# A change to a kernel

A Trainium2 kernel in raw Bass. Each change is traced through the code before it is run; then its result is given, and at the end why.

## The inputs

From the reference program:

~~~python
kernel_name = 'mk_gnn_resnorm_d1_gnn_r16_bf87d7'
_drawn_inputs = setup_inputs
def setup_inputs(seed: int=0):
    np.random.seed(seed)
    _w = jnp.asarray
    def _rec_inputs():
        import jax
        import jax.numpy as jnp
        _gk = jax.random.key(seed)
        x = 0.0002542 + 0.9999 * jax.random.normal(jax.random.fold_in(_gk, 1), (6250, 128), jnp.float32)
        src = jax.random.randint(jax.random.fold_in(_gk, 2), (100000,), 0, 6250, jnp.int32)
        dst = jnp.minimum((6250 * jax.random.uniform(jax.random.fold_in(_gk, 3), (100000,)) ** 2.0).astype(jnp.int32), 99999)
        _o = jnp.argsort(dst, stable=True)
        src = src[_o]
        dst = dst[_o]
        edge_type_4 = jax.random.randint(jax.random.fold_in(_gk, 12), (100000,), 0, 4, jnp.int32)
        return (x, src, dst, edge_type_4)
    x, src, dst, edge_type_4 = _rec_inputs()
    def _L0_gnn_setup():
        import jax, jax.numpy as jnp
        import numpy as np
        N_NODES = 6250
        N_EDGES = 40000
        D = 128
        N_REL = 4
        N_LAYERS = 3
        def _rgcn_conv(x, edge_index, edge_type, W, root, bias):
            src, dst = (edge_index[0], edge_index[1])
            x_src = x[src]
            out = x @ root + bias
            for r in range(N_REL):
                mask = (edge_type == r).astype(x.dtype)
                s = jax.ops.segment_sum(x_src * mask[:, None], dst, num_segments=N_NODES)
                c = jax.ops.segment_sum(mask, dst, num_segments=N_NODES)
                mean = s / jnp.maximum(c, 1.0)[:, None]
                out = out + mean @ W[r]
            return out
        key = jax.random.key(seed)
        k = jax.random.split(key, 6)
        edge_index = jax.random.randint(k[0], (2, N_EDGES), 0, N_NODES, dtype=jnp.int32)
        edge_type = jax.random.randint(k[1], (N_EDGES,), 0, N_REL, dtype=jnp.int32)
        x_init = jax.random.normal(k[2], (N_NODES, D), dtype=jnp.float32)
        scale = 1.0 / np.sqrt(D)
        weights = jax.random.normal(k[3], (N_LAYERS, N_REL, D, D), dtype=jnp.float32) * scale
        roots = jax.random.normal(k[4], (N_LAYERS, D, D), dtype=jnp.float32) * scale
        biases = jax.random.normal(k[5], (N_LAYERS, D), dtype=jnp.float32) * 0.01
        return {'edge_index': edge_index, 'edge_type': edge_type, 'x_init': x_init, 'weights': weights, 'roots': roots, 'biases': biases}
    _L0_gnn_all = _L0_gnn_setup()
    _L0_gnn_in = {k: v for k, v in _L0_gnn_all.items() if k in ('weights', 'roots', 'biases')}
    del _L0_gnn_all
    return {'x': x, 'src': src, 'dst': dst, 'edge_type_4': edge_type_4, 'L0_gnn_weights': _L0_gnn_in['weights'], 'L0_gnn_roots': _L0_gnn_in['roots'], 'L0_gnn_biases': _L0_gnn_in['biases']}
def setup_inputs(seed=0):
    import zlib
    import numpy as np
    out = dict(_drawn_inputs(seed))
    spreads = {}
    factors = {'L0_gnn_biases': 7.639}
    for name, (base, spread) in spreads.items():
        noise = np.random.default_rng([zlib.crc32(name.encode()), seed]).standard_normal(out[name].shape)
        drawn = base * np.exp(spread * noise) if base else spread * noise
        out[name] = jnp.asarray(drawn.astype(out[name].dtype))
    for name, factor in factors.items():
        out[name] = (out[name] * factor).astype(out[name].dtype)
    return out
~~~

## The kernel

This version passes the check below. Parts that the changes do not touch are left out, as marked.

~~~python
import math
import numpy as np
import concourse.bass as bass
import concourse.mybir as mybir
from contextlib import ExitStack
F32 = mybir.dt.float32
I32 = mybir.dt.int32
U8 = mybir.dt.uint8
BF16 = mybir.dt.bfloat16
F16 = mybir.dt.float16
F32R = mybir.dt.float32r
ALU = mybir.AluOpType
ACT = mybir.ActivationFunctionType
AX = mybir.AxisListType
P = 128
D = 128
NR = 4
# ... lines 18 to 27 left out
CH, PIECE, TAHEAD, LATER = 4, 2, 4, 2
GATHER = 1.36, 1.25
LAST = 10
class Plan:
    def __init__(self, N, E):
        self.N, self.E = N, E
# ... lines 34 to 36 left out
        self.NB = NB = -(-N // P)
        node = lambda g: N * (g / NG) ** 2
# ... lines 39 to 41 left out
        while len(self.win) < max(WINDOWS):
# ... lines 43 to 47 left out
            m = (h - g) * 512 * (P if w < DENSE else BUCKET) / N
# ... lines 49 to 54 left out
        self.D = min(DENSE, len(self.win))
        self.NK = -(-N // BUCKET)
# ... lines 57 to 59 left out
        for (_, _, c), k in zip(self.win, self.parts):
# ... lines 61 to 65 left out
        self.quads = [list(range(a, min(a + 4, self.NK))) for a in range(0, self.NK, 4)]
        self.duos = [list(range(a, min(a + 2, self.NK))) for a in range(0, self.NK, 2)]
        self.W = [min(w, len(self.win)) for w in WINDOWS]
        self.G1 = [self.win[w - 1][1] for w in self.W]
        self.sparse = [list(range(a, NG)) for a in self.G1]
        self.KH = []
        self.most = np.full(2 * NP, 2.0 * FAR, np.float32)
        for w, g in zip(self.W, self.G1):
# ... lines 74 to 82 left out
        for w, (a, b, _) in enumerate(self.win):
# ... lines 84 to 87 left out
            cur.append(w)
        self.phases.append(cur)
        self.binned = [range(self.W[li - 1] if li else 0, self.W[li]) for li in range(NL)]
# ... lines 91 to 96 stand in the diff
def odd_rows(n, kind):
    w = (n + 1) // 3
    return np.pad(np.arange(n + 1, dtype=kind).reshape(3, w), ((0, 0), (0, 1))).ravel()
def constants(N, E):
    pl = Plan(N, E)
    e = np.arange(P, dtype=np.float32)
    return {
# ... lines 104 to 110 stand in the diff
        "c_odd16": np.tile(odd_rows(NR * P, np.float16), (P, 1)),
        "c_irep": np.tile(np.repeat(np.arange(max([P] + [c * pl.NB for _, _, c in pl.win]), dtype=np.float16), 4), (P, 1)),
    }
def schedule(pl, R, first):
    land = 2.5
    NPC = len(pl.pieces)
    NX = -(-pl.NB // 4)
    layers = []
    def cost(li, it):
# ... lines 120 to 124 left out
        if it[0] == "C":
            c, m = pl.win[it[1]][2], len(pl.pieces[it[2]])
            if it[1] in pl.built[li]:
                return m * (0.44 + 0.22 * c), 0.44 * m * c, 1.0 * m
# ... lines 129 to 140 stand in the diff
        NS = len(sparse)
        ntile = [min(4, pl.NT - 4 * g) for g in sparse]
        gather = GATHER[li > 0]
# ... lines 144 to 146 left out
        arrive, eaten, items = [], [], []
# ... lines 148 to 150 left out
        if 0 in pl.binned[li]:
# ... lines 152 to 155 left out
            dense += xs + [("N", 0)]
        for w in range(pl.D, W):
            assert li
        for w in range(min(W, pl.D)):
            nxt = bins(w + 1) if w + 1 in pl.binned[li] else []
            many = len(nxt)
            for k in range(NPC):
                if li and w == 0 and k % 2 == 0:
                    dense.append(("X", li, k // 2))
                dense.append(("C", w, k))
                if k == 6 and w:
                    dense.append(("G", w - 1))
                while nxt and (many - len(nxt)) * (NPC - 6) < many * (k + 1):
                    dense.append(nxt.pop(0))
                if k == NPC - 4:
                    dense.append(("M", w))
                    if w + 1 in pl.binned[li]:
                        dense.append(("N", w + 1))
                if k == NPC - 2 and w + 1 == pl.D and w + 1 < W:
                    dense.append(("T", w + 1, 0))
            dense.append(("F", w))
        ND = len(pl.duos)
        for w in range(pl.D, W):
            nxt = bins(w + 1) if w + 1 in pl.binned[li] else []
            many = len(nxt)
            for k in range(ND):
                if k % 2 == 0 and k // 2 + 1 < len(pl.quads):
                    dense.append(("T", w, k // 2 + 1))
                elif k == ND - 1 and w + 1 < W:
                    dense.append(("T", w + 1, 0))
                dense.append(("B", w, k))
# ... lines 187 to 192 left out
                if k == ND - 3:
                    dense.append(("M", w))
                    if w + 1 in pl.binned[li]:
                        dense.append(("N", w + 1))
            dense += [("D", w, ND - 1), ("F", w)]
        dense.append(("G", W - 1))
# ... lines 199 to 204 left out
        def summed(it):
# ... lines 206 to 208 left out
            items.append(it)
# ... lines 210 to 213 left out
        def flush():
            b = batches.pop(0)
            items.append(("A", tuple(it for it, _ in b)))
            for it, _ in b:
                added[it[0] == "G"] += 1
            log.append((pe, added[0]))
        def step_pool():
# ... lines 221 to 225 left out
            if li == 0:
                before = -1 if n < first else n - first if n < first + R else n - R
# ... lines 228 to 232 left out
        while True:
# ... lines 234 to 250 left out
            more = li < NL - 1 and x_done and (done < full or (late and added[1] == W and full >= KH))
# ... lines 252 to 256 left out
            elif ready and (pe >= max(ready[0][1] + EASE, row_at + ROWS) or (over and (len(ready) > 2 or not more))):
                items.append(("E", ready.pop(0)[0]))
# ... lines 259 to 261 left out
            elif more and len(ready) < 3:
                k = done if done < full else late.pop(0)
                done += done < full
                items.append(("R", k))
                ready.append((k, pe))
            elif li == NL - 1 and x_done and done < full and (full - done >= 4 or full == pl.NB):
                take = min(4, full - done)
                items.append(("L", tuple(range(done, done + take))))
                done += take
                pe += 0.9
            elif li == NL - 1 and late and added[1] == W and full >= KH:
                items += [("L", tuple(late[a:a + 4])) for a in range(0, len(late), 4)]
                pe += 0.25 * len(late)
                late = []
            elif nx and (free or nx[0] != "G") and (nx[0] != "C" or li or n >= min(first, NS)) and (n == NS or (nx[0] == "X" and not li) or due <= pe):
# ... lines 277 to 279 left out
                else:
                    items.append(nx)
                if nx[0] == "F" and nx[1] + 1 < min(W, pl.D) and not pl.second[li][nx[1]] and not pl.second[li][nx[1] + 1]:
# ... lines 283 to 302 left out
        layers.append(items)
    return layers
def rgcn_kernel(nc, x, src, dst, typ, weights, roots, biases, c_ident, c_iota, c_tri, c_col, c_need,
                c_most, c_odd, c_odd16, c_irep, out):
    N, E = x.shape[0], src.shape[0]
    pl = Plan(N, E)
    NP, NG, NT, NB, NSL, TH = pl.NP, pl.NG, pl.NT, pl.NB, pl.NSL, pl.TH
    NT4 = NP * 8
    NW = NB * P + P
    NK = NR * N
# ... lines 313 to 320 left out
    TB = 3
# ... lines 322 to 326 left out
    W = len(pl.win)
    NCH, NPC = len(pl.chunks), len(pl.pieces)
    NX = -(-NB // 4)
    bw = [min(P, N - k * P) for k in range(NB)]
    sgroups = [(li, g) for li in range(NL) for g in pl.sparse[li]]
    sbase = [sum(len(pl.sparse[j]) for j in range(li)) for li in range(NL)]
    wbase = [sum(pl.W[:li]) for li in range(NL)]
# ... lines 334 to 336 left out
    width = [c * k for (_, _, c), k in zip(pl.win, pl.parts)]
    DN, NKB, NQD, ND = pl.D, pl.NK, len(pl.quads), len(pl.duos)
    CUT = 4 * pl.win[DN - 1][1]
# ... lines 340 to 343 left out
    acc_at, acc_of, bank_of, t_uses = {}, {}, {}, []
    banks, ends_at = 0, []
    ta = tv = tm = ny = 0
    for b in range(NX):
# ... lines 348 to 354 stand in the diff
            if it[0] == "A":
                for j, s in enumerate(it[1]):
                    bank_of[li, s] = (banks % 2, j, ends_at[banks - 2] if banks > 1 else 0)
# ... lines 358 to 361 left out
            elif it[0] == "C" and it[1] in pl.built[li]:
                for i in pl.pieces[it[2]]:
                    t_of[li, it, i] = len(t_uses)
                    ta += 1
                    t_uses.append(("s_tA", ta))
# ... lines 367 to 373 stand in the diff
                t_uses.append(("s_gv", len(duo_no)))
            elif it[0] == "M":
                t_of[li, it] = len(t_uses)
                tm += 1
                t_uses.append(("s_mb", tm))
            elif it[0] == "E":
                t_of[li, it] = len(t_uses)
                ny += 1
                t_uses.append(("s_yev", NB + ny))
            elif it[0] == "L":
                t_of[li, it] = len(t_uses)
                tv += 1
                t_uses.append(("s_tV", tv))
                lasts.append(it[1])
    def added(li, pos):
        k = layers[li][pos][1]
        if k < pl.KH[li]:
            return acc_at[li, pos]
        last = max([n for n, g in enumerate(pl.sparse[li]) if pl.need[g] <= k])
        return acc_of[li, ("S", last)]
    y_no = {(0, k): k for k in range(NB)}
    for li, items in enumerate(layers):
        for it in items:
            if it[0] == "E":
                y_no[li + 1, it[1]] = len(y_no)
    piece_no, chunk_no = {}, {}
    for li, items in enumerate(layers):
        for it in items:
            if it[0] == "C":
                piece_no[li, it] = len(piece_no)
                chunk_no.setdefault((li, it[1], it[2] // 2), len(chunk_no))
    cbase = [sum(1 for l, _ in piece_no if l < li) for li in range(NL)]
    dbase = [sum(1 for l, _, _ in duo_no if l < li) for li in range(NL)]
    x_order = [it for items in layers for it in items if it[0] == "X"]
    x_no = {it: n for n, it in enumerate(x_order)}
    f_no = {(li, ("F", w)): wbase[li] + w for li in range(NL) for w in range(pl.W[li])}
    pairs, first_of, of_block, last_of = [], {}, {}, {}
    for li, it in ((li, it) for li, items in enumerate(layers) for it in items):
        if it[0] == "C" and it[1] in pl.built[li]:
            _, w, k = it
# ... lines 414 to 419 left out
    for v, (w, _, _) in enumerate(pairs):
# ... lines 421 to 425 left out
    with ctx:
        sb = lambda name, shape, dt=F32: ctx.enter_context(nc.sbuf_tensor(name, shape, dt))
# ... lines 428 to 431 left out
        h_dram = [x] + [nc.dram_tensor(f"hrows{li}", [N, D], F32).ap() for li in range(1, NL)]
        acc_dram = nc.dram_tensor("acc_dram", [(NB + 1) * P, D], F32).ap()
        NC = -(-(NK + P) // P)
# ... lines 435 to 441 stand in the diff
        odd_f, odd_h = sb("odd_f", [P, P + 4]), sb("odd_h", [P, NR * P + 4], F16)
        odd128f, odd512 = rows3(odd_f[:], P), rows3(odd_h[:], NR * P)
        irep = sb("irep", [P, 4 * max([P] + width)], F16)
# ... lines 445 to 449 left out
        basew = sb("basew", [P, W + 1])
        starts = [g for g, _, _ in pl.win] + [pl.win[-1][1]]
# ... lines 452 to 454 left out
        delta = sb("delta", [P, W])
# ... lines 456 to 463 left out
        B = sb("node", [P, NW])
# ... lines 465 to 468 left out
        S = sb("S", [P, NS, 4, P + 2])
# ... lines 470 to 475 left out
        cinvr = sb("cinvr", [P, -(-DN // 3), P])
        quarter = lambda w: 32 * (w % 3 if w < DN else (w - DN) % 3)
        assert W - DN <= 3 * NR
        def weights_of(w):
            a = quarter(w)
            return cinvr[a:a + NR, w // 3, :] if w < DN else wt[a:a + NR, 0, (w - DN) // 3, :]
# ... lines 482 to 532 left out
        oT = sb("oT", [P, 2, 2, 4 * P], F32R)
# ... lines 534 to 547 left out
        psT = [ps("psT0", [P, 512]), ps("psT1", [P, 512])]
        psD, psB = ps("psD", [P, 512]), ps("psB", [P, 512])
        psC = [psD, psB]
        tbank = lambda u: (psT + psY)[u % TB]
        banks_of = lambda li, w: psC[pl.second[li][w]]
        names = ("s_e0 s_e1 s_e2 s_k0 s_k1 s_c s_x0 s_x1 s_x2 s_b s_w0 s_w1 s_fill s_idx s_dst s_tot s_prod s_end s_car s_aw s_vio "
# ... lines 554 to 560 stand in the diff
        s_yd = [sem(f"s_yd{i}") for i in range(YS)]
        s_as = [sem(f"s_as{i}") for i in range(AS)]
        s_z = [sem(f"s_z{i}") for i in range(NZ)]
        s_xs = [sem(f"s_xs{i}") for i in range(YS)]
# ... lines 565 to 570 left out
        block_no = {n: k for (_, k), n in y_no.items()}
        store_inc = lambda n: (16 if n < NB else 32) * len(row_parts(bw[block_no[n]]))
        stored = lambda n: sum(store_inc(m) for m in range(n % YS, n + 1, YS))
        def sum_cols(e, li, it):
            bank, j, count = bank_of[li, it]
            if j == 0 and count:
                e.wait_ge(q["s_acc"], count)
            return part[bank][:, j * P:(j + 1) * P]
        def t_free(e, u):
            if u >= TB:
                s, count = t_uses[u - TB]
                e.wait_ge(q[s], count)
        def store_y(e, li, k):
            n = y_no[li, k]
            e.wait_ge(q["s_yev"], n + 1)
            for a, b in row_parts(bw[k]):
                e.dma_start(Y[li % 2][NR * (P * k + a):NR * (P * k + b), :].rearrange("(n r) f -> n (r f)", r=NR),
                            yst[a:b, n % YS, 0:NR * D]).then_inc(s_yd[n % YS], 16)
# ... lines 589 to 608 left out
        def sync_engine(e):
# ... lines 610 to 616 left out
            k = N // P
            for a, b in row_parts(N - k * P):
# ... lines 619 to 635 left out
            for t, c in ((need_t, c_need), (most_t, c_most), (dumpc, c_col)):
# ... lines 637 to 667 left out
        def sp_fast(e):
            last_piece = {cc: piece_no[li, ("C", w, min(2 * k + 1, NPC - 1))] for (li, w, k), cc in chunk_no.items()}
# ... lines 670 to 675 left out
            def x_load(n):
                _, l, b = x_order[n]
# ... lines 678 to 686 left out
            for li, items in enumerate(layers):
                order = [(w, k) for w in range(min(pl.W[li], DN)) if w not in pl.built[li] for k in range(NCH)]
# ... lines 689 to 719 left out
                for it in items:
# ... lines 721 to 731 left out
                    elif it[0] == "C":
                        _, w, p = it
                        k = p // 2
                        cc = chunk_no[li, w, k]
                        if w in pl.built[li] and piece_no[li, it] == last_piece[cc]:
                            e.wait_ge(q["s_cv"], last_piece[cc] + 1)
                            e.dma_start(a_view(w, k), aring[:, cc % AS, 0:len(pl.chunks[k]), :]).then_inc(s_as[cc % AS], 16)
                        while li and order and last_piece[chunk_no[li, 0, 0] + loaded - AS] <= piece_no[li, it] + TAHEAD:
# ... lines 740 to 742 left out
                    elif it[0] == "B":
# ... lines 744 to 762 left out
        for n, (_, g) in enumerate(sgroups):
# ... lines 764 to 871 left out
        def tensor_engine(e):
            def xt(b):
# ... lines 874 to 878 left out
                if b == nxt1 // 4:
                    e.wait_ge(q["s_x2"], 16 * (1 + len(row_parts(N % P))))
# ... lines 881 to 930 left out
        def pe_fast(e):
# ... lines 932 to 935 left out
            for li, items in enumerate(layers):
                for pos, it in enumerate(items):
# ... lines 938 to 952 left out
                    elif it[0] == "C":
                        pe_chunk(e, li, it)
                    elif it[0] == "T":
                        pe_spread(e, li, it)
                    elif it[0] == "B":
# ... lines 958 to 960 left out
                    elif it[0] == "M":
                        w = it[1]
                        u = t_of[li, it]
                        if w in pl.binned[li]:
# ... lines 965 to 967 left out
                        for r in range(NR):
                            last = e.matmul(tbank(u)[:, r * P:(r + 1) * P], ident[o:o + NR, o + r:o + r + 1].to_broadcast([NR, P]),
                                            weights_of(w), start=True, stop=True)
                        last.then_inc(q["s_bc"], 1)
                    elif it[0] == "G":
                        f = f_no[li, ("F", it[1])]
# ... lines 974 to 978 left out
                    elif it[0] == "L":
                        e.wait_ge(q["s_acc"], acc_at[li, pos])
                        u = t_of[li, it]
                        t_free(e, u)
                        for j, k in enumerate(it[1]):
                            last = e.transpose(tbank(u)[0:bw[k], j * D:(j + 1) * D],
                                               B[:, P * k:P * k + bw[k]], ident[:])
                        last.then_inc(q["s_fin"], 1)
        def pe_bins(e, w, g):
            a, b, _ = pl.win[w]
            n, v = width[w], g % NPB
            if g == a and w:
                e.wait_ge(q["s_n1"], w)
                li = [li for li in range(NL) if w in pl.binned[li]][0]
                taken = [v for v in range(pl.W[li]) if pl.second[li][v]]
                if taken:
                    e.wait_ge(q["s_fd"], f_no[li, ("F", taken[-1])] + 1)
            e.wait_ge(q["s_pb"], g + 1)
            e.wait_ge(q["s_pv"], g + 1)
            for i in range(4):
                t = 4 * g + i
                first, end = t == 4 * a, t == 4 * b - 1
                e.matmul(psB[:, 0:2 * n], pbp(v)[:, :, i], pbc(v, n)[:, :, i], start=first, stop=end, skip_group_check=True)
# ... lines 1002 to 1005 left out
        def pe_chunk(e, li, it):
            _, w, kc = it
            cc = piece_no[li, it]
# ... lines 1009 to 1011 left out
            f = f_no[li, ("F", w)]
# ... lines 1013 to 1018 left out
            def dense(slot, i, t_at, ends):
                m = bw[i]
                a = afull[0:m, slot, i % PIECE, :]
                if built:
                    e.wait_ge(q["s_tA"], t_uses[t_at][1])
                for s in range(2):
                    last = e.matmul(bank[:], xs[0:m, s, i, :], a, start=(i == 0 and s == 0), stop=(i == NB - 1 and s == 1))
                if ends:
                    last.then_inc(q["s_dn"], 1)
# ... lines 1028 to 1032 left out
            for i in ks:
                u = t_of[li, it, i]
                t_free(e, u)
                for j in range(c):
                    v = of_block[w, i] + j
                    e.wait_ge(q["s_oh"], v + 1)
                    e.matmul(tbank(u)[:], ohs[:, batch_of[v][0] % NQ, :, batch_of[v][1]], ohk[:, v % NO, 0:NR * P], start=(j == 0),
# ... lines 1040 to 1043 left out
            while kc == NPC - 1 and behind:
                dense(*behind.pop(0))
        def bank_free(e, li, w):
            last = [v for v in range(w) if pl.second[li][v] == pl.second[li][w]]
            e.wait_ge(q["s_fd"], f_no[li, ("F", last[-1])] + 1 if last else wbase[li])
        def pe_spread(e, li, it):
            _, w, k = it
            u = t_of[li, it]
            e.wait_ge(q["s_n1"], w + 1)
            t_free(e, u)
            for j, b in enumerate(pl.quads[k]):
                o = pl.slot0[w] + b
                last = e.matmul(tbank(u)[:, j * P:(j + 1) * P], recr[:, o:o + 1].to_broadcast([P, P]), ident16[:],
                                start=True, stop=True)
            last.then_inc(q["s_bt"], 1)
        def pe_pick(e, li, it):
# ... lines 1060 to 1066 stand in the diff
                for i in blocks:
                    m = bw[i]
                    last = e.matmul(tbank(u)[:, j * 2 * D:(j + 1) * 2 * D], oT[0:m, n % 2, i % 2, o:o + P], xs[0:m, :, i, :],
                                    start=(i == blocks[0]), stop=(i == blocks[-1]))
            last.then_inc(q["s_bg"], 1)
        def pe_sums(e, li, it):
            _, w, k = it
            n = duo_no[li, w, k]
            if k == 0:
                bank_free(e, li, w)
            e.wait_ge(q["s_gv"], n + 1)
            e.wait_ge(q["s_ok"], n + 1)
            for j, b in enumerate(pl.duos[k]):
# ... lines 1080 to 1083 left out
            last.then_inc(q["s_bdn"], 1)
        def act_out(e, li, k):
# ... lines 1086 to 1092 left out
            if li:
                e.wait_ge(q["s_rm"], n + 1)
                e.activation(yst[0:bw[k], n % YS, NR * D:(NR + 1) * D], psY[1][0:bw[k], P:P + D], ACT.Copy)
                e.activation(B[:, P * k:P * k + bw[k]], psY[1][:, 0:bw[k]], ACT.Identity,
# ... lines 1097 to 1102 stand in the diff
            e.dma_start(wt[:, 0], weights[0].rearrange("r i o -> i r o")).then_inc(q["s_w0"], 16)
            e.dma_start(rt[:, 0], roots[0]).then_inc(q["s_w0"], 16)
            e.dma_start(bt[:], biases.rearrange("l o -> o l")).then_inc(q["s_b"], 16)
# ... lines 1106 to 1108 left out
            def cp(b):
                e.wait_ge(q["s_st"], b + 1)
                n = min(4 * P, N - 4 * P * b)
                e.activation(B[:, 4 * P * b:4 * P * b + n], psT[b % 2][:, 0:n], ACT.Copy).then_inc(q["s_tA"], 1)
# ... lines 1113 to 1118 left out
            for b in range(NX):
                n = min(4 * P, N - 4 * P * b)
                e.wait_ge(q["s_rm"], min(4 * b + 4, NB))
                e.activation(B[:, 4 * P * b:4 * P * b + n], psY[b % 2][:, 0:n], ACT.Identity,
                             bias=bt[:, 0:1]).then_inc(q["s_rev"], min(4, NB - 4 * b))
            e.wait_ge(q["s_aw"], 1)
            for i in range(1, len(pl.phases)):
# ... lines 1126 to 1131 left out
                e.activation(sc, onesf[:, 0:1].to_broadcast([P, sc.shape[1]]), ACT.Copy, scale=0.0).then_inc(q["s_zero"], 1)
            branch(e, "ACT", act_fast)
        def act_fast(e):
            def values(g):
                w = [w for w, (a, b, _) in enumerate(pl.win) if a <= g < b][0]
                n, v = width[w], g % NPB
                e.wait_ge(q["s_pc"], g + 1)
                if g >= NPB:
                    e.wait_ge(q["s_pu"], g - NPB + 1)
                for i in range(4):
# ... lines 1142 to 1149 stand in the diff
                def turn(it):
                    if it in turned or it[1] in pl.built[li]:
                        return
                    turned.add(it)
                    n, cc, m = piece_no[li, it], chunk_no[li, it[1], it[2] // 2], len(pl.pieces[it[2]])
                    o = it[2] % 2 * PIECE
                    if n == cbase[li] and dbase[li]:
                        e.wait_ge(q["s_bdn"], dbase[li])
                    e.wait_ge(s_as[cc % AS], 16 * (cc // AS + 1))
                    e.wait_ge(q["s_dn"], n - AF + 1)
                    e.activation(afull[:, n % AF, 0:m, :], aring[:, cc % AS, o:o + m, :], ACT.Copy).then_inc(q["s_cv"], 1)
                def handle(it):
                    nonlocal lb
                    if it[0] == "E":
                        act_out(e, li + 1, it[1])
                    elif it[0] == "M":
                        u = t_of[li, it]
                        f = f_no[li, ("F", it[1])]
# ... lines 1168 to 1170 left out
                        e.activation(ms, tbank(u)[:], ACT.Copy).then_inc(q["s_mb"], 1)
                    else:
                        m = len(it[1])
                        e.wait_ge(q["s_sq"], lb + 1)
                        e.activation(sd[:, 0:m], mv[:, 0:m, 1], ACT.Sqrt, bias=epst[:, 0:1]).then_inc(q["s_sd"], 1)
                        lb += 1
                held, widened = None, 0
                for pos, it in enumerate(items):
                    if held and (it[0] in "EMLXFPB" or widened >= LATER or (it[0] == "C" and it[1] in pl.built[li])):
# ... lines 1180 to 1190 left out
                    elif it[0] == "B":
                        n, m = duo_no[li, it[1], it[2]], len(pl.duos[it[2]])
                        e.wait_ge(q["s_bg"], n + 1)
# ... lines 1194 to 1199 stand in the diff
                            turn(ahead)
                        widened += 1
                    elif it[0] == "C" and it[1] in pl.built[li]:
                        _, w, kc = it
                        n, cc = piece_no[li, it], chunk_no[li, w, kc // 2]
                        c, m, half = pl.win[w][2], len(pl.pieces[kc]), kc % 2 * PIECE
# ... lines 1206 to 1208 left out
                        if n >= AF:
                            e.wait_ge(q["s_dn"], n - AF + 1)
                        for j, i in enumerate(pl.pieces[kc]):
                            u = t_of[li, it, i]
                            e.wait_ge(q["s_bd"], of_block[w, i] + c)
                            e.activation(afull[:, n % AF, j, :], tbank(u)[:], ACT.Copy).then_inc(q["s_tA"], 1)
                        if cc >= AS:
                            e.wait_ge(s_as[cc % AS], 16 * (cc // AS))
                        e.wait_ge(q["s_tA"], t_uses[u][1])
                        e.activation(aring[:, cc % AS, half:half + m, :], afull[:, n % AF, 0:m, :], ACT.Copy).then_inc(q["s_cv"], 1)
                if held:
                    handle(held)
        def x_parts(e, it):
            n = x_no[it]
            _, l, b = it
            ks = list(range(4 * b, min(4 * b + 4, NB)))
            if l:
                e.wait_ge(q["s_dn"], cbase[l])
                if dbase[l]:
                    e.wait_ge(q["s_bg"], dbase[l])
            else:
                e.wait_ge(q["s_vio"], 1)
            e.wait_ge(s_xs[n % YS], 16 * sum(len(z_moves(list(range(4 * c, min(4 * c + 4, NB)))))
                                             for _, _, c in x_order[n % YS:n + 1:YS]))
            return [(lambda s, a=a, c=c, rr=rr: xs[0:rr, s, ks[a]:ks[a] + c - a, :].rearrange("p k f -> p (k f)"),
                     yst[0:rr, n % YS, a * P:c * P]) for a, c, rr in z_parts(ks)]
        def vector_engine(e):
# ... lines 1236 to 1256 left out
            e.memset(B[:, N:NW], 0.0)
            for w, (_, _, c) in enumerate(pl.win):
# ... lines 1259 to 1285 left out
            def rank_counts(i):
# ... lines 1287 to 1291 left out
                if i == 0:
                    link(e.tensor_tensor(m3, blk[:, c0:c1].unsqueeze(1).to_broadcast([P, NB, n]),
                                         iota[:, 0:NB].unsqueeze(2).to_broadcast([P, NB, n]), ALU.is_equal))
                else:
                    e.wait_ge(q["s_rep"], 1 + sum(j <= i for j in fresh))
                    m = max([1] + [j for j in fresh if j <= i])
                    link(e.tensor_tensor(m3, blk16[:, c0:c1].unsqueeze(1).to_broadcast([P, nb, n]), rep_of(m)[:, 0:nb, 0:n],
                                         ALU.is_equal))
# ... lines 1300 to 1305 left out
            def rank_scan(i):
# ... lines 1307 to 1312 left out
                if i == 0:
                    e.tensor_copy(basew[:], psGR[:, 400:400 + W + 1])
# ... lines 1315 to 1344 left out
            def records():
# ... lines 1346 to 1348 left out
                for r in range(NR):
                    e.tensor_scalar(tmask[:, :, r], tmpi, float(r), None, ALU.is_equal)
                e.tensor_scalar(val0[:], tmp2, 1.0, None, ALU.add)
                for w, (a, b, _) in enumerate(pl.win):
                    e.tensor_scalar(relw[:, 4 * a:4 * b], dstc[:, 4 * a:4 * b], basew[:, w:w + 1], None, ALU.subtract)
                link(e.tensor_tensor(delta[:], basew[:, 1:W + 1], basew[:, 0:W], ALU.subtract))
# ... lines 1355 to 1449 left out
            link(e.tensor_tensor(rowt[0:1, 0, 0, 0:NP - 3], brow[0:1, 0, 0:NP - 3], brow[0:1, 0, 3:NP], ALU.is_equal))
# ... lines 1451 to 1455 left out
        def dve_fast(e):
# ... lines 1457 to 1461 left out
            def build(n):
# ... lines 1463 to 1465 left out
                for i, t in enumerate(tiles[g]):
                    last = e.tensor_scalar(run3(S[:, n % NS, i, 0:P + 1]), odd128f, relc[:, t:t + 1], wc[:, t:t + 1],
                                           ALU.is_equal, ALU.mult)
                last.then_inc(q["s_S"], 1)
            def add(li, sums):
                for i, it in enumerate(sums):
                    g = sgroups[sbase[li] + it[1]][1] if it[0] == "S" else pl.win[it[1]][0]
                    v = e.value_load(base_ap[0:1, base_col(g):base_col(g) + 1], min_val=0, max_val=NW - P)
                    if i == 0:
# ... lines 1475 to 1479 left out
                        if in_g:
                            e.wait_ge(q["s_fp"], f_no[li, ("F", max(in_g))] + 1)
# ... lines 1482 to 1484 left out
                    bank, j, _ = bank_of[li, it]
                    w = B[:, bass.ds(v, P)]
                    e.tensor_tensor(w, w, part[bank][:, j * P:(j + 1) * P], ALU.add).then_inc(q["s_acc"], 1)
            def bins(g):
                w = [w for w, (a, b, _) in enumerate(pl.win) if a <= g < b][0]
# ... lines 1490 to 1493 left out
                e.tensor_tensor(pbe(v, n), by4(irep[:, 0:4 * n]), of4(colc, n), ALU.is_equal).then_inc(q["s_pc"], 1)
                e.tensor_tensor(pbp(v), by4(irep[:, 0:4 * P]), of4(place[:, 0, :], P), ALU.is_equal)
                e.tensor_tensor(pbn(v), by4(irep[:, 0:4 * P]), of4(place[:, 1, :], P), ALU.is_equal)
# ... lines 1497 to 1499 left out
            def onehots(upto):
                while built[0] < min(upto, len(pairs)):
# ... lines 1502 to 1505 left out
                    n, first = batch_of[v]
                    if not first and n >= NQ:
# ... lines 1508 to 1510 left out
                    if not first:
                        m = len(batches[n])
                        e.tensor_tensor(ohs[:, n % NQ, :, 0:m], by4(irep[:, 0:4 * P])[:, :, 0:m],
                                        recr[:, at:at + m].unsqueeze(1).to_broadcast([P, P, m]), ALU.is_equal)
                    e.tensor_scalar(run3(ohk[:, v % NO, :]), odd512, reck[:, at:at + 1], None, ALU.is_equal
                                    ).then_inc(q["s_oh"], 1)
                    built[0] += 1
            def ahead(li, pos):
                for it in layers[li][pos:]:
                    if it[0] == "C":
# ... lines 1521 to 1523 left out
                    if it[0] == "N":
                        return
            def last_stage(b, it):
                ks = it[1]
                z = zx[:, b % NZ]
                u = t_of[NL - 1, it]
                e.wait_ge(q["s_fin"], b + 1)
                e.wait_ge(s_z[b % NZ], z_uses[b][0])
                for a, c, rr in z_parts(ks):
                    last = e.tensor_tensor(z[0:rr, a:c, :], tbank(u)[0:rr, a * D:c * D].rearrange("p (k f) -> p k f", f=D),
                                           z[0:rr, a:c, :], ALU.add)
                last.then_inc(q["s_tV"], 1)
                e.wait_ge(q["s_tV"], t_uses[u][1])
# ... lines 1537 to 1554 left out
            def take(w):
# ... lines 1556 to 1560 left out
                link(e.tensor_scalar(cnt[:], iota[0:NR, :], delta[0:NR, w:w + 1], cf4[:, g % 2, g // 2:g // 2 + 1],
                                     ALU.is_equal, ALU.mult))
                g = starts[w]
                link(e.tensor_tensor(cnt[:, 0:1], cnt[:, 0:1], cf4[:, g % 2, g // 2:g // 2 + 1], ALU.max))
                link(e.scalar_tensor_tensor(cnt[:], psB[0:NR, 3 * P:4 * P], 1.0, cnt[:], ALU.max, ALU.max))
                link(e.reciprocal(weights_of(w), cnt[:]))
                e.sem_inc(q["s_n1"], 1)
# ... lines 1568 to 1576 stand in the diff
                last.then_inc(q["s_ot"], 1)
            duos = [(w, k) for _, w, k in duo_no]
            def keys(n):
                w, k = duos[n]
                if n > 2:
                    e.wait_ge(q["s_bdn"], n - 2)
                for j, b in enumerate(pl.duos[k]):
                    at = pl.slot0[w] + b
                    last = e.tensor_scalar(run3(okb[:, n % 3 * 2 + j, 0:NR * P + 1]), odd512, reck[:, at:at + 1], None, ALU.is_equal)
                last.then_inc(q["s_ok"], 1)
# ... lines 1587 to 1590 left out
            lb, pending, spread = 0, None, None
            for li, items in enumerate(layers):
                for pos, it in enumerate(items):
                    if pending and it[0] != "C":
# ... lines 1595 to 1607 left out
                    elif it[0] == "N":
                        take(it[1])
                    elif it[0] == "C" and it[1] in pl.built[li]:
                        onehots(first_of[it, "end"])
                    elif it[0] == "R":
                        k = it[1]
                        e.wait_ge(q["s_acc"], added(li, pos))
                        b = B[:, P * k:P * k + bw[k]]
# ... lines 1616 to 1622 left out
                    elif it[0] == "F":
# ... lines 1624 to 1626 left out
                        if w < DN:
                            e.wait_ge(q["s_dn"], piece_no[li, ("C", w, NPC - 1)] + 1)
                        else:
                            e.wait_ge(q["s_bdn"], duo_no[li, w, ND - 1] + 1)
# ... lines 1631 to 1637 stand in the diff
                        spread = li, it
                    elif it[0] == "B":
                        _, w, k = it
# ... lines 1641 to 1647 stand in the diff
                        pending = (lb, it)
                        lb += 1
            if pending:
# ... lines 1651 to 1671 left out
        def equal_keys(limit, dump):
            dve(lambda e, i: e.tensor_scalar(g_kb, iota[:], 0.0, g_key, ALU.mult, ALU.add))
            step("PE", lambda e, i: e.transpose(psT[1][:, 0:P], g_kb, ident[:]))
            dve(lambda e, i: e.tensor_scalar(g_m, psT[1][:, 0:P], g_key, None, ALU.is_equal))
            dve(lambda e, i: e.tensor_tensor(g_ml, g_m, lower, ALU.mult))
            dve(lambda e, i: e.tensor_reduce(g_pri, g_ml, AX.X, ALU.add))
            dve(lambda e, i: e.tensor_scalar(g_f, g_pri, 0.0, None, ALU.is_equal))
            dve(lambda e, i: e.scalar_tensor_tensor(g_f, g_key, float(limit), g_f, ALU.is_lt, ALU.mult))
            dve(lambda e, i: e.scalar_tensor_tensor(g_t, g_key, dumpc[:, dump:dump + 1], g_f, ALU.subtract, ALU.mult))
            dve(lambda e, i: e.tensor_tensor(g_sidx[:], g_t, dumpc[:, dump:dump + 1], ALU.add))
# ... lines 1682 to 1697 left out
        def sum_tile(li):
# ... lines 1699 to 1704 left out
            equal_keys(N, 0)
# ... lines 1706 to 1710 left out
        def general_steps():
# ... lines 1712 to 1719 left out
            for li in range(NL):
# ... lines 1721 to 1725 left out
                for k in range(NB):
                    w = bw[k]
                    blk = B[:, P * k:P * k + w]
# ... lines 1729 to 1743 left out
                    else:
# ... lines 1745 to 1750 left out
                        step("ACT", lambda e, i, w=w: e.activation(sd[0:w, 0:1], mv[0:w, 0, 1:2], ACT.Sqrt, bias=epst[0:w, 0:1]))
# ... lines 1752 to 1755 left out
        def general(e, name):
            token = {n: q["t" + n] for n in ("SP", "PE", "ACT", "DVE", "POOL")}
            def emit(items, i, follows):
                for n, item in enumerate(items):
                    after_this = items[n + 1] if n + 1 < len(items) else follows
                    if item[0] == "loop":
                        first = item[2][0]
                        if any(s[0] == name for s in item[2]):
                            with e.Fori(0, item[1]) as j:
                                emit(item[2], j, first)
# ... lines 1766 to 1794 left out
                e.sem_inc(token["DVE"], 1)
# ... lines 1796 to 1817 left out
~~~

## The check

Each version is built for the chip and then run in the instruction-level simulator with its race detector on. The run must end, and the outputs must be finite and agree with the reference within bounds. A version can fail by a data race, a semaphore race, a deadlock, NaN or inf, wrong values, a read of memory that it has not written, or a refusal by the build. The simulator fills memory that was never written with NaN and refuses most reads of bytes that still belong to an earlier tile. The race detector takes semaphore waits and drains, with what follows from them, as order. Queue order serves between TensorE's matmuls and transposes, except in the row-tile case below; on another engine it does not order a compute instruction's write after an earlier compute instruction's read, whatever the distance. It also counts as data races, when nothing orders them, two engines on one PSUM bank and 32-partition quadrant, reads included; two matmuls from different row tiles of one tiling mode into one bank and quadrant; and two Pool instructions in which different Q7 cores both read or both write the same 16 partitions, the cores being counted from each operand's start partition. A wait on an engine's compute instruction covers its earlier compute instructions. Most reads of SBUF or PSUM bytes last written under another tensor's name are refused, padding included.

## Change 1, to the kernel above

~~~diff
--- before.py
+++ after.py
@@ -91,6 +91,7 @@
         self.built = [range(min(b.start, self.D), min(b.stop, self.D)) for b in self.binned]
         self.second = [[(w not in self.binned[li]) and (self.binned[li].start - w) % 2 == 0 for w in range(self.W[li])]
                        for li in range(NL)]
+        self.shared = [len(b) > 2 for b in self.binned]
         self.span = [4 * (self.win[p[-1]][1] - self.win[p[0]][0]) for p in self.phases]
         self.SCN = max(n * self.parts[p[0]] for n, p in zip(self.span, self.phases))
         assert self.W[0] <= self.D
@@ -104,7 +105,7 @@
         "c_ident": np.eye(P, dtype=np.float32),
         "c_iota": np.tile(e, (P, 1)),
         "c_tri": np.stack([(e[None, :] < e[:, None]), (e[:, None] < e[None, :])], 1).astype(np.float32),
-        "c_col": np.stack([N + e, NR * N + e, e, e + P], 1).astype(np.float32),
+        "c_col": np.stack([N + e, NR * N + e, e, e + P, -e, -(e + P), np.ones(P)], 1).astype(np.float32),
         "c_need": (P * np.array(pl.need, np.float32)).reshape(pl.NP, 2),
         "c_most": pl.most.reshape(pl.NP, 2),
         "c_odd": np.tile(odd_rows(P, np.float32), (P, 1)),
@@ -129,12 +130,9 @@
             return m * 0.44, 0.0, 0.4 * m
         if it[0] == "T":
             return 0.3, 0.0, 0.0
-        if it[0] == "B":
-            m = len(pl.duos[it[2]])
-            return 0.23 * m, 0.47 * m, 0.3 * m
-        if it[0] == "D":
-            m = len(pl.duos[it[2]])
-            return 0.46 * m, 0.47 * m, 0.0
+        if it[0] in "BD":
+            m, half = len(pl.duos[it[2]]), pl.shared[li]
+            return (0.23 if it[0] == "B" else 0.46) * m, (0.45 if half else 0.36) * m, (0.3 if half else 0.44) * m
         return {"N": (0.0, 2.0, 0.0), "M": (0.5, 0.0, 0.6), "F": (0.0, 0.7, 0.0), "G": (0.9, 0.6, 0.0)}[it[0]]
     for li in range(NL):
         W, KH, sparse = pl.W[li], pl.KH[li], pl.sparse[li]
@@ -348,7 +346,9 @@
         ta += 1
         t_uses.append(("s_tA", ta))
     t_of, lasts = {}, []
-    quad_no, duo_no = {}, {}
+    quad_no, duo_no, made = {}, {}, {}
+    nd = na = 0
+    by_dve = lambda li, it: pl.shared[li] and it[2] % 2 == 0
     for li, items in enumerate(layers):
         for n, it in enumerate(items):
             acc_at[li, n] = acc_total
@@ -367,7 +367,9 @@
             elif it[0] == "T":
                 t_of[li, it] = len(t_uses)
                 quad_no[li, it[1], it[2]] = len(quad_no)
-                t_uses.append(("s_ot", len(quad_no)))
+                nd, na = (nd + 1, na) if by_dve(li, it) else (nd, na + 1)
+                made[li, it[1], it[2]] = ("s_ot", nd) if by_dve(li, it) else ("s_oa", na)
+                t_uses.append(made[li, it[1], it[2]])
             elif it[0] == "B":
                 t_of[li, it] = len(t_uses)
                 duo_no[li, it[1], it[2]] = len(duo_no)
@@ -435,7 +437,7 @@
         cnt_dram = nc.dram_tensor("cnt_dram", [NC * P, 1], F32).ap()
         a_dram = [nc.dram_tensor(f"a_dram{w}", [P, NB * NR * P], F16).ap() for w in range(W)]
         ident, iota = sb("ident", [P, P]), sb("iota", [P, P])
-        dumpc = sb("dumpc", [P, 4])
+        dumpc = sb("dumpc", [P, 7])
         ident16 = sb("ident16", [P, P], F16)
         rows3 = lambda z, n: z.rearrange("p (a c) -> p a c", a=3)[:, :, 0:(n + 1) // 3]
         run3 = lambda z: z.rearrange("p (a c) -> p a c", a=3)
@@ -554,7 +556,7 @@
                  "s_tp s_tev s_fl s_small s_sm s_st s_xt s_pb s_pc s_pv s_pu "
                  "s_ym s_rm s_yev s_rev s_tA s_tV s_S s_pe s_acc s_fin s_sq s_sd s_no s_v2 s_v3 "
                  "s_zero s_rep s_bd s_oh s_dn s_fd s_fp s_bc s_mb s_xa s_cv tSP tPE tACT tDVE tPOOL gd gp s_xw s_n1 "
-                 "s_bt s_ot s_bg s_gv s_ok s_bdn").split()
+                 "s_bt s_ot s_oa s_oz s_bg s_gv s_ok s_bdn").split()
         q = {n: sem(n) for n in names}
         s_ring = [sem(f"s_ring{i}") for i in range(R)]
         s_spare = [sem(f"s_spare{i}") for i in range(SPARE)]
@@ -1060,7 +1062,8 @@
             _, w, k = it
             u, n = t_of[li, it], quad_no[li, w, k // 2]
             t_free(e, u)
-            e.wait_ge(q["s_ot"], n + 1)
+            s, count = made[li, w, k // 2]
+            e.wait_ge(q[s], count)
             for j, b in enumerate(pl.duos[k]):
                 o = (b % 4) * P
                 blocks = [i for i in (2 * b, 2 * b + 1) if i < NB]
@@ -1097,6 +1100,10 @@
                              bias=bt[:, li:li + 1]).then_inc(q["s_rev"], 1)
         layouts = [(pl.span[i], pl.parts[p[0]]) for i, p in enumerate(pl.phases)]
         fresh = [i for i in range(2, len(layouts)) if layouts[i] != layouts[i - 1]]
+        def slot_free(e, n):
+            if n > 1:
+                last = [v for (l, w, k), v in duo_no.items() if quad_no[l, w, k // 2] == n - 2][-1]
+                e.wait_ge(q["s_bg"], last + 1)
         def scalar_engine(e):
             e.dma_start(ident[:], c_ident).then_inc(q["s_c"], 16)
             e.dma_start(xn[:, 0:nxt0, :], x[0:nxt0 * P, :].rearrange("(k p) f -> p k f", p=P)).then_inc(q["s_x0"], 16)
@@ -1142,8 +1149,18 @@
                     t = 4 * g + i
                     last = e.activation(pbc(v, n)[:, n:2 * n, i], pbe(v, n)[:, :, i], ACT.Copy, scale=val1[:, t:t + 1])
                 last.then_inc(q["s_pv"], 1)
+            def apart(li, it):
+                n, m = quad_no[li, it[1], it[2]], len(pl.quads[it[2]])
+                e.wait_ge(q["s_bt"], n + 1)
+                slot_free(e, n)
+                for b in range(2):
+                    last = e.activation(oT[:, n % 2, b, 0:m * P], tbank(t_of[li, it])[:, 0:m * P], ACT.Abs, bias=dumpc[:, 4 + b:5 + b])
+                last.then_inc(q["s_oz"], 1)
+                e.wait_ge(q["s_oz"], made[li, it[1], it[2]][1])
+                e.activation(oT[:, n % 2, 0:2, 0:m * P], oT[:, n % 2, 0:2, 0:m * P], ACT.Relu, bias=dumpc[:, 6:7], scale=-1.0
+                             ).then_inc(q["s_oa"], 1)
             values(0)
-            lb = 0
+            lb, spread = 0, None
             for li, items in enumerate(layers):
                 order = [it for it in items if it[0] == "C"]
                 turned = set()
@@ -1194,6 +1211,17 @@
                         if n > 1:
                             e.wait_ge(q["s_bdn"], n - 1)
                         e.activation(gs[:, n % 2, 0:2 * D * m], tbank(t_of[li, it])[:, 0:2 * D * m], ACT.Copy).then_inc(q["s_gv"], 1)
+                        if spread:
+                            if not by_dve(*spread):
+                                apart(*spread)
+                            spread = None
+                    elif it[0] == "T":
+                        spread = li, it
+                    elif it[0] == "F" and it[1] + 1 == DN and it[1] + 1 < pl.W[li]:
+                        if not by_dve(*spread):
+                            e.wait_ge(q["s_dn"], piece_no[li, ("C", it[1], NPC - 1)] + 1)
+                            apart(*spread)
+                        spread = None
                     elif it[0] == "C" and it[1] not in pl.built[li]:
                         n = it[1] * NPC + it[2]
                         for ahead in order[n:n + TAHEAD + 1]:
@@ -1568,9 +1596,7 @@
             def compare(li, it):
                 n, m = quad_no[li, it[1], it[2]], len(pl.quads[it[2]])
                 e.wait_ge(q["s_bt"], n + 1)
-                if n > 1:
-                    last = [v for (l, w, k), v in duo_no.items() if quad_no[l, w, k // 2] == n - 2][-1]
-                    e.wait_ge(q["s_bg"], last + 1)
+                slot_free(e, n)
                 for b in range(2):
                     last = e.tensor_scalar(oT[:, n % 2, b, 0:m * P], tbank(t_of[li, it])[:, 0:m * P], dumpc[:, 2 + b:3 + b], None,
                                            ALU.is_equal)
@@ -1631,7 +1657,8 @@
                         e.wait_ge(q["s_mb"], f + 1)
                         e.tensor_tensor(ms, banks_of(li, w)[:], ms, ALU.mult).then_inc(q["s_fd"], 1)
                         if w + 1 == DN and w + 1 < pl.W[li]:
-                            compare(*spread)
+                            if by_dve(*spread):
+                                compare(*spread)
                             spread = None
                             keys(duo_no[li, DN, 0])
                     elif it[0] == "T":
@@ -1641,7 +1668,8 @@
                         if k + 1 < ND or w + 1 < pl.W[li]:
                             keys(duo_no[li, w, k] + 1)
                         if spread:
-                            compare(*spread)
+                            if by_dve(*spread):
+                                compare(*spread)
                             spread = None
                     elif it[0] == "L":
                         last_stage(lb, it)
~~~

### Trace

1. Hunks in order.
- Plan: `shared` per layer, true when `len(binned) > 2`.
- `c_col` becomes [128, 7], adding -e, -(e+P) and 1.
- Costs of B and D change, so the emitted order may shift.
- Bookkeeping: `nd`, `na`, `by_dve` and `made`. T's `t_uses` entry becomes `s_ot` or `s_oa`.
- `dumpc` widens to [P, 7]. Semaphores `s_oa` and `s_oz` are added.
- `pe_pick` waits on `made`.
- `slot_free` is factored out of `compare`.
- ScalarE gets `apart` (Abs, Abs, Relu on `oT`) and T, B and F handling.
- VectorE runs `compare` only when `by_dve`.

2. Values. The bank holds `recr` broadcast by an identity matmul. The old result was `x == e` or `x == e+P`. The new one is Abs(x + bias) with bias column 4 or 5, so |x-e| or |x-e-P|, then Relu(-1*y + 1). For x=130, partition 2, b=1: |130-130| = 0 gives 1. Partition 3 gives |-1| = 1, hence 0. Any integer farther away gives a negative argument, hence 0. For integers the two forms agree. The lines filling `recr` are left out, but the old test compared it with integers and it is a float16 key, exact over 0..255. Rounding of a large distance on storing to F32R cannot bring it near 1.

3. Legality. ScalarE may read PSUM and write SBUF. Each bias is a [P,1] fp32 column. The three-operation form `func(scale*in+bias)` matches. The Trainium skill's ScalarE page says relu and abs sit in every table set, so no missing function follows. The Relu covers `oT[:, n % 2, 0:2, 0:m*P]`, at most 1024 elements per partition, inside the tensor's [2,2,512]. For NB=49 there are NK=25 buckets, seven quads and a last quad with m=1: 128 columns of each half are written, and `pe_pick` reads only `o:o+P` with o=0. No unwritten column is read.

4. Does ScalarE read `dumpc` before it is loaded? `apart` first waits `s_bt` n+1. PE raises it after `e.wait_ge(q["s_n1"], w + 1)`, and VectorE issues `s_n1` in `take`, after set-up. The old `compare` on VectorE also read `dumpc`. Its load wait is among omitted lines, and the loop `for t, c in ((need_t, ...), (dumpc, c_col))` writes all seven columns in one load. Whatever wait covers columns 2 and 3 covers 4 to 6, and the order reaches ScalarE through `s_n1`, then `s_bt`. That wait is unseen.

5. ScalarE same-engine hazard. Abs b=0 and Abs b=1 write `oT`; the second carries `s_oz`. Relu reads both after `e.wait_ge(q["s_oz"], made[...][1])`. For the first ScalarE-made quad na=1 and `s_oz`=1; for the tenth both are 10. Both counts advance in T order, since each T is served before the next one overwrites `spread`. A wait on the second Abs covers the first. The hazard closes there.

6. Slot reuse across engines. Quad n uses slot n%2, last held by n-2, perhaps made by VectorE. `slot_free` waits `s_bg` of the last duo of n-2; PE's pick of that duo waited on `made` of n-2. Thus the old write, the PE reads and the new write are ordered whichever engine wrote. The old in-place Relu of n-2 is covered as well, since it carries `s_oa`. With n<2 there is no former quad.

7. Semaphore counts. A shared layer with quads 0..6: VectorE makes 0,2,4,6 and ScalarE 1,3,5. For the first such window `s_ot` goes 1,2,3,4 and `s_oa` goes 1,2,3. `compare` still has one `s_ot` increment and is skipped exactly when `by_dve` is false. In an unshared layer all seven go to `s_oa`. PE's `e.wait_ge(q[s], count)` uses the per-engine number. Each semaphore has one incrementing engine.

8. PSUM bank reuse. Three banks rotate. A later writer of T's bank waits `t_uses[u-3]`, now `s_oa` for these quads. Relu follows both bank reads, so the bank is released only after ScalarE has finished reading. No PE write meets a ScalarE read.

9. Can a cycle form in the steady loop? Order is T(w,1), B(w,0), B(w,1), T(w,2), B(w,2). ScalarE serves T(w,1) after B(w,0)'s copy into `gs`. That copy waits `s_bg` of B(w,0), which needs quad 0 only. PE's B(w,2) needs quad 1, which ScalarE makes after B(w,0). `slot_free` for quad 2 needs duo 1, picked before T(w,2). Near the end: T6=u, B10=u+1, M=u+2, B11=u+3; B11 waits T6, served at B10. It closes.

10. What if items sit between T and its B? T=u, then two E or L items, then B=u+3: PE's B would wait for `apart`, while `apart` waits behind that B's `s_bg`. VectorE did not have this dependence. T costs 0.3 in the scheduler and E needs `row_at + ROWS` spacing, so one E is plausible and two in that gap are not. An L needs four newly finished blocks each. Sparse groups of 512 edges near the high nodes cover about half a block each, so two L in a row there are unlikely. ROWS, EASE and the release of `full` are left out, so this remains a small risk, not a finding.

11. First spread quad. It is T(DN,0) after C(NPC-2), then C(NPC-1), then F. ScalarE at F waits `s_dn` of the last piece, then runs `apart`. All turns or built pieces for that C were issued by ScalarE at or before the C item. The last piece (NB=49, pieces of two) is not built there and uses no bank. An L there could be u+1. A third L at u+3, in the unshared last layer, would make PE wait for `apart`, while ScalarE handles L before F: it needs three closely spaced L items. T(DN,1) and B(DN,0) follow F and are fine. `spread` is set by the T, with no B between, so `*spread` is not None.

12. VectorE after the change. At F it still clears `spread` and calls `keys`; at B it calls `keys` first, then perhaps `compare`. Skipping `compare` drops waits on `s_bt` and `s_bg`. `keys` has its own `s_bdn` wait for `okb`, and `ms` is guarded by `s_mb`, so neither depended on those dropped waits.

13. Space grows by three floats per partition in `dumpc`, plus two semaphores. The totals cannot be formed from the printed lines, and the growth is small.

14. Weighing. The riskiest access is the in-place Relu on `oT`, closed by the `s_oz` wait, and the slot's reuse, closed by `slot_free`. The remaining doubt is a bank-rotation deadlock if the new cost numbers place two bank users between a T and its B. Nothing printed produces that. The forecast is a pass.

Verdict before the run: it passes the check (chance of passing: 79 in 100).

### Result

The version passed the check. It also gave the right result on a Trainium2 chip.

## Why change 1 passed

A near version failed with a data race:

~~~text
PsumBankConflict: PSUM bank conflict (core 0): DVE READ(psT0) and the earlier Activation READ(psT0) both use PSUM bank 4, partitions 0-31, and nothing orders them: the earlier instruction is Activation instruction #1031 and engine DVE is only synchronized with Activation instructions through #1027.
Prior Instruction I-22079 : ACT Activation wait:S[s_bt]>=1 out=[dt.float32r@oT_set+512:[[2048, 128], [1, 512]]] in=[dt.float32@psT0_set:[[512, 128], [1, 512]], dt.float32@dumpc_set+5:[[7, 128], [1, 1]], 1, 0] func=ActivationFunctionType.Abs  update:S[s_oz]++1
[cut]
~~~

From that version to this one (the hunks that bear on the fault; 3 others are left out):

~~~diff
--- before.py
+++ after.py
@@ -347,6 +347,7 @@
         t_uses.append(("s_tA", ta))
     t_of, lasts = {}, []
-    quad_no, duo_no, half_no = {}, {}, {}
+    quad_no, duo_no, made = {}, {}, {}
     nd = na = 0
+    by_dve = lambda li, it: pl.shared[li] and it[2] % 2 == 0
     for li, items in enumerate(layers):
         for n, it in enumerate(items):
@@ -367,9 +368,7 @@
                 t_of[li, it] = len(t_uses)
                 quad_no[li, it[1], it[2]] = len(quad_no)
-                if pl.shared[li]:
-                    nd += 1
-                na += 1
-                half_no[li, it[1], it[2]] = (nd, na)
-                t_uses.append(("s_oa", na))
+                nd, na = (nd + 1, na) if by_dve(li, it) else (nd, na + 1)
+                made[li, it[1], it[2]] = ("s_ot", nd) if by_dve(li, it) else ("s_oa", na)
+                t_uses.append(made[li, it[1], it[2]])
             elif it[0] == "B":
                 t_of[li, it] = len(t_uses)
@@ -1158,12 +1152,11 @@
             def apart(li, it):
                 n, m = quad_no[li, it[1], it[2]], len(pl.quads[it[2]])
-                first = 1 if pl.shared[li] else 0
                 e.wait_ge(q["s_bt"], n + 1)
                 slot_free(e, n)
-                for b in range(first, 2):
+                for b in range(2):
                     last = e.activation(oT[:, n % 2, b, 0:m * P], tbank(t_of[li, it])[:, 0:m * P], ACT.Abs, bias=dumpc[:, 4 + b:5 + b])
                 last.then_inc(q["s_oz"], 1)
-                e.wait_ge(q["s_oz"], n + 1)
-                e.activation(oT[:, n % 2, first:2, 0:m * P], oT[:, n % 2, first:2, 0:m * P], ACT.Relu, bias=dumpc[:, 6:7], scale=-1.0
+                e.wait_ge(q["s_oz"], made[li, it[1], it[2]][1])
+                e.activation(oT[:, n % 2, 0:2, 0:m * P], oT[:, n % 2, 0:2, 0:m * P], ACT.Relu, bias=dumpc[:, 6:7], scale=-1.0
                              ).then_inc(q["s_oa"], 1)
             values(0)
@@ -1220,11 +1213,13 @@
                         e.activation(gs[:, n % 2, 0:2 * D * m], tbank(t_of[li, it])[:, 0:2 * D * m], ACT.Copy).then_inc(q["s_gv"], 1)
                         if spread:
-                            apart(*spread)
+                            if not by_dve(*spread):
+                                apart(*spread)
                             spread = None
                     elif it[0] == "T":
                         spread = li, it
                     elif it[0] == "F" and it[1] + 1 == DN and it[1] + 1 < pl.W[li]:
-                        e.wait_ge(q["s_dn"], piece_no[li, ("C", it[1], NPC - 1)] + 1)
-                        apart(*spread)
+                        if not by_dve(*spread):
+                            e.wait_ge(q["s_dn"], piece_no[li, ("C", it[1], NPC - 1)] + 1)
+                            apart(*spread)
                         spread = None
                     elif it[0] == "C" and it[1] not in pl.built[li]:
@@ -1603,6 +1598,8 @@
                 e.wait_ge(q["s_bt"], n + 1)
                 slot_free(e, n)
-                e.tensor_scalar(oT[:, n % 2, 0, 0:m * P], tbank(t_of[li, it])[:, 0:m * P], dumpc[:, 2:3], None,
-                                ALU.is_equal).then_inc(q["s_ot"], 1)
+                for b in range(2):
+                    last = e.tensor_scalar(oT[:, n % 2, b, 0:m * P], tbank(t_of[li, it])[:, 0:m * P], dumpc[:, 2 + b:3 + b], None,
+                                           ALU.is_equal)
+                last.then_inc(q["s_ot"], 1)
             duos = [(w, k) for _, w, k in duo_no]
             def keys(n):
@@ -1661,5 +1658,5 @@
                         e.tensor_tensor(ms, banks_of(li, w)[:], ms, ALU.mult).then_inc(q["s_fd"], 1)
                         if w + 1 == DN and w + 1 < pl.W[li]:
-                            if pl.shared[li]:
+                            if by_dve(*spread):
                                 compare(*spread)
                             spread = None
@@ -1672,5 +1669,5 @@
                             keys(duo_no[li, w, k] + 1)
                         if spread:
-                            if pl.shared[li]:
+                            if by_dve(*spread):
                                 compare(*spread)
                             spread = None
~~~

The riskiest place is the T bank, which now has two possible readers: ScalarE in `apart` and VectorE in `compare`. The code makes them exclusive for each quad. `by_dve = lambda li, it: pl.shared[li] and it[2] % 2 == 0` selects VectorE, and both streams test it at B and at the `DN` F. The chosen engine reads the bank for both halves. `made` gives PE that engine's own count, and the same pair in `t_uses` holds the bank until the last read.

The near version split each quad instead. In a shared layer `apart` ran `range(first, 2)` with `first = 1`, while `compare` read the same `tbank` for half 0. Both waited on `s_bt`, and neither waited on the other.

The message shows this: Activation #1031 waits `s_bt>=1`, reads `psT0` with bias `dumpc_set+5` and writes `oT_set+512`, which is quad 0, half 1. The DVE reader of `psT0` is likely `compare`'s half 0, as the message does not name its instruction. The deciding rule, in both the message and the Trainium skill's PSUM page, is that two engines may not be unordered on one bank and quadrant, reads included. The page measured ScalarE-read with VectorE-read raising the error on chip.

The trace in hindsight. Step 7 decided it ("skipped exactly when `by_dve` is false"), with step 8's release. But step 8 only asks about a PE write against a ScalarE read; the two-reader conflict of the near version is never posed.

False, step 10: "An L needs four newly finished blocks each". The code also accepts `full == pl.NB`, and the `late` branch emits several L items in a row.

The pass settles, for the schedule it ran, the bank-rotation deadlock doubt of steps 10 and 11 and the seating of step 13. Step 4 rested on a left-out load wait, step 2 on left-out `recr` lines and an unsupported claim about F32R rounding, and step 10 on left-out `ROWS`, `EASE` and `full`.

To carry over. When work on a PSUM bank is shared between ScalarE and VectorE, check that no bank is read by both without a wait between them; disjoint outputs do not help, since two reads of one bank and quadrant collide.
